# A change to a kernel

A Trainium2 kernel in raw Bass. Each change is traced through the code before it is run; then its result is given, and at the end why.

## The inputs

From the reference program:

~~~python
kernel_name = 'mk_early_fusion_embed_d1_tok_img512_r4_51fb14'
~~~

The reference program's inputs, by name, type and shape:

~~~text
x: float32 [64, 3, 196, 196]
x_txt: int32 [64, 32]
L0_tok_W: float32 [128, 588]
L0_tok_b: float32 [128]
L0_tok_token: float32 [1, 128]
L0_tok_pos: float32 [197, 128]
L0_txt_emb2: float32 [25000, 128]
L0_txt_emb3: float32 [25000, 128]
L0_txt_emb4: float32 [25000, 128]
L0_attn_w: float32 [511]
L0_attn_uv_w: float32 [128, 640]
L0_attn_o_w: float32 [256, 128]
L0_attn_gamma: float32 [2, 128]
L0_attn_beta: float32 [2, 128]
L0_attn_g: float32 []
L0_attn_res_scale: float32 [128]
L0_ffn_gate_w: float32 [8, 128]
L0_ffn_gate_b: float32 [8]
L0_ffn_sw1: float32 [2, 512, 128]
L0_ffn_sb1: float32 [2, 512]
L0_ffn_sw2: float32 [2, 128, 512]
L0_ffn_sb2: float32 [2, 128]
L0_ffn_rw1: float32 [8, 512, 128]
L0_ffn_rb1: float32 [8, 512]
L0_ffn_rw2: float32 [8, 128, 512]
L0_ffn_rb2: float32 [8, 128]
~~~

## The kernel

This version passes the check below. Parts that the changes do not touch are left out, as marked.

~~~python
from collections import namedtuple
from contextlib import ExitStack
import numpy as np
import concourse.bass as bass
from concourse import mybir
FP32 = mybir.dt.float32
FP16 = mybir.dt.float16
I32 = mybir.dt.int32
U32 = mybir.dt.uint32
ALU = mybir.AluOpType
ACT = mybir.ActivationFunctionType
AXX = mybir.AxisListType.X
P = 128
IMGS, CHANNELS, SIDE, GRID = 64, 3, 196, 14
PATCHES = GRID * GRID
PATCH_DIM = CHANNELS * (SIDE // GRID) ** 2
TEXT = 32
SEQ = 1 + PATCHES + TEXT
CHUNKS = ((0, 117), (117, 112))
assert CHUNKS[1][0] + CHUNKS[1][1] == SEQ
PAIRS = IMGS // 2
PAIR_SEQ = 2 * SEQ
PAIR_PATCHES = 2 * PATCHES
NCH = 2 * IMGS
KP, KN = 126, 4
KREST = PATCH_DIM - KP * KN
HID = 128
E_GAU = 256
VOCAB, BASE = 25000, 257
EXPERTS, SHARED, F = 8, 2, 512
NF = F // P
ALL_EXPERTS = EXPERTS + SHARED
W2_AT = ALL_EXPERTS * F
SHARED_W2 = SHARED * F
# ... lines 35 to 41 stand in the diff
TILE_CH = TILE // P
TILES = (2 * TOKENS + EXPERTS * (TILE - 1)) // TILE
WORDS = -(-TILES // 4)
# ... lines 45 to 51 stand in the diff
REGION = TOKENS + TILE
ROW_BUFS = 4
GROUP = 2 * len(CHUNKS) * 2
GROUPS = PAIRS // 2
SPARE = EXPERTS * REGION
SLOT_ROWS = SPARE + TILE
UNUSED = float(1 << 20)
EPS = 1e-5
TINY = 1e-30
Done = namedtuple("Done", "t_out r_out centred exps tagged again_out scattered ws_done top_kept slots_up mid_ready sil t_ready routed lg_read w_late b2_up")
class Own:
    def __init__(self, eng, sem, start=0):
        self.eng, self.sem, self.n = eng, sem, start
    def did(self, instruction):
        instruction.then_inc(self.sem, 1)
        self.n = self.n + 1
    def wait(self):
        self.eng.wait_ge(self.sem, self.n)
def settle(eng):
    eng.nop(nofuse=True)
def pair_loop(eng, step, lo, hi):
    for i in range(lo, hi):
        step(i, i % 2)
def build(nc, xmain, xrest, tokw_main, tokw_rest, txt, tokb, token, pos, emb2, emb3, emb4,
          w_rel, uv_w, o_w, gamma, beta, g, res, gate_w, gate_b, ffn_w, ffn_b1, shared_b2, routed_b2, out):
    x2t_dram = nc.dram_tensor("x2t_dram", [PAIRS, P, PAIR_SEQ], FP32).ap()
    x2r_dram = nc.dram_tensor("x2r_dram", [PAIRS, P, 4, ROW], FP32).ap()
    slots_dram = nc.dram_tensor("slots_dram", [SLOT_ROWS, ROW], FP32).ap()
    y_dram = nc.dram_tensor("y_dram", [2 * TOKENS, HID], FP32).ap()
    with ExitStack() as keep:
# ... lines 82 to 100 left out
        attend, done = embed_and_attend(
            nc, keep, bank, acc, w_shared, w_routed, b1, ident, top8, slot_2nd, tag_2nd, region_at, next_at, ones, b2, shared_col, x_cols, row_bufs, slot_1st,
            xmain, xrest, tokw_main, tokw_rest, txt, tokb, token, pos, emb2, emb3, emb4, w_rel, uv_w, o_w, gamma, beta, g, res,
            gate_w, gate_b, ffn_w, ffn_b1, shared_b2, routed_b2, x2t_dram, x2r_dram, slots_dram)
        experts = experts_and_combine(
            nc, keep, done, bank, acc, w_shared, w_routed, b1, ident, top8, slot_2nd, tag_2nd, region_at, next_at, ones, b2, shared_col, x_cols,
            row_bufs, x2t_dram, x2r_dram, slots_dram, y_dram, out)
# ... lines 108 to 128 left out
def embed_and_attend(nc, keep, bank, acc, w_shared, w_routed, b1, ident, top8, slot_2nd, tag_2nd, region_at, next_at, ones, b2, shared_col,
                     x_cols, row_bufs, slot_1st, xmain, xrest, tokw_main, tokw_rest, txt, tokb, token, pos, emb2, emb3, emb4,
                     w_rel, uv_w, o_w, gamma, beta, g, res, gate_w, gate_b, ffn_w, ffn_b1, shared_b2, routed_b2,
                     x2t_dram, x2r_dram, slots_dram):
    with ExitStack() as ctx:
# ... lines 134 to 201 left out
        rows_again = [space[:, 0:4 * ROW].rearrange("p (c w) -> p c w", w=ROW) for space in (x_space, stage)]
# ... lines 203 to 215 left out
        again_in, tagged = sem("again_in"), sem("tagged")
        again_out = [sem(f"again_out{n}") for n in range(2)]
# ... lines 218 to 231 left out
        xa_ready, xnT_hi, uvw_hi, uvw_ready = sem("xa_ready"), sem("xnT_hi"), sem("uvw_hi"), sem("uvw_ready")
        uav_ready, mid_ready, x2_ready, lg_read = sem("uav_ready"), sem("mid_ready"), sem("x2_ready"), sem("lg_read")
        top_ready, chosen = sem("top_ready"), sem("chosen")
        rows_hi, rows_ready = sem("rows_hi"), sem("rows_ready")
        bn_front, bn_mid, mv_ready, mv2_ready = sem("bn_front"), sem("bn_mid"), sem("mv_ready"), sem("mv2_ready")
        txt_copied, hn_ready, xnT_ready, sil, qk_ready = (
            sem("txt_copied"), sem("hn_ready"), sem("xnT_ready"), sem("sil"), sem("qk_ready"))
        hash_set, esum1, esum_ready = sem("hash_set"), sem("esum1"), sem("esum_ready")
        scaled_ready, residual_ready, t_hi, t_ready = (
            sem("scaled_ready"), sem("residual_ready"), sem("t_hi"), sem("t_ready"))
        var_ready, rstd_ready, scl_ready, shift_ready = sem("var_ready"), sem("rstd_ready"), sem("scl_ready"), sem("shift_ready")
        var2_ready, rstd2_ready, shift2_ready = sem("var2_ready"), sem("rstd2_ready"), sem("shift2_ready")
        ws_hi, ws_done, top_kept = sem("ws_hi"), sem("ws_done"), sem("top_kept")
        b2_zeroed, b2_loaded, b2_up = sem("b2_zeroed"), sem("b2_loaded"), sem("b2_up")
        N_W = 10
        FIRST_BANKS, BANKS_UP = 3, 19
        def block_in_dram(i):
            if i < SHARED_BLOCKS:
                at = i % SHARED * F + i // SHARED * W2_AT
                return ffn_w[:, at:at + F].rearrange("p (f c) -> p f c", c=P)
            part, half = divmod(i - SHARED_BLOCKS, EXPERTS // BLOCK_SLICES)
            first = SHARED + half * BLOCK_SLICES
            at = part // NF * W2_AT + first * F
            return ffn_w[:, at:at + BLOCK_SLICES * F].rearrange("p (e c) -> p e c", c=F)[:, :, part % NF * P:(part % NF + 1) * P]
        def block_on_chip(i, low):
            if i < SHARED_BLOCKS:
                return w_shared[low][:, i * WBLOCK:(i + 1) * WBLOCK]
            part, half = divmod(i - SHARED_BLOCKS, EXPERTS // BLOCK_SLICES)
            return w_routed[low][part][:, half * WBLOCK:(half + 1) * WBLOCK]
# ... lines 261 to 268 stand in the diff
            return isinstance(i, int) and i + 3 >= PAIRS
        def steps(eng, step, end=PAIRS + 4):
            for i in range(-3, end):
                step(i, i % 2, i // 2, i % 4)
        def sync(sp, between):
            def load_x(i, parity):
                sp.dma_start(xin[0:KP, parity, 0:KN, :], xmain[i]).then_inc(x_in[parity], 16)
                sp.dma_start(xin[0:KREST, parity, KN, :], xrest[i]).then_inc(x_in[parity], 16)
            def load_w(i):
                if i > 0:
                    sp.wait_ge(ws_done, i)
                sp.dma_start(wstage, block_in_dram(i)).then_inc(ws_in, 16)
            sp.dma_start(tshi[:, :, :], txt).then_inc(txt_in, 16)
            load_x(0, 0)
            for dst, src in ((tokw[0:KP, 0:KN, :], tokw_main), (tokw[0:KREST, KN, :], tokw_rest)):
                sp.dma_start(dst, src).then_inc(tokw_in, 16)
            for dst, src in ((posb[:, :], pos), (tokbt[:, 0:1], tokb), (tokbt[:, 1:2], token)):
                sp.dma_start(dst, src).then_inc(pos_in, 16)
            load_x(1, 1)
            sp.wait_ge(zeroed, 1)
            for dst, src in ((uvw[:, :], uv_w), (gb[:, 0:2], gamma), (gb[:, 2:4], beta),
                             (gs[:, :], g), (resb[:, :], res), (gatew[:, :], gate_w),
                             (gateb[:, :], gate_b), (ow[:, :, :], o_w)):
                sp.dma_start(dst, src).then_inc(w_in, 16)
            for c, (at, n) in enumerate(CHUNKS):
                sp.dma_start(rel[0:n, c, :], w_rel[at:at + n, :]).then_inc(w_in, 16)
            load_w(0)
            sp.wait_ge(b2_zeroed, 1)
            for n, row in enumerate((0, B2_LO)):
                sp.dma_start(b2_in[row:row + 1, n, :], routed_b2[0:1, :]).then_inc(b2_loaded, 16)
            for s in range(SHARED):
                sp.dma_start(shared_col[:, s:s + 1], shared_b2[0, s:s + 1, :].rearrange("o d -> d o")).then_inc(b2_loaded, 16)
            sp.dma_start(b1[:, :], ffn_b1).then_inc(w_late, 16)
            def store_x2(b, parity, buf):
                sp.wait_ge(rows_ready, b + 1)
                sp.dma_start(x2r_dram[b], rows_1st[:, buf]).then_inc(r_out[buf], 16)
                sp.wait_ge(t_ready, b + 1)
                sp.dma_start(x2t_dram[b], x2T16[:, parity].bitcast(FP32).rearrange("p h n -> p (h n)")
                             ).then_inc(t_out[parity], 16)
            def step(i, p, j, q):
                if exists(i + 5):
                    sp.wait_ge(tok_done, i + 4)
                    load_x(i + 5, (p + 5) % 2)
                if 0 < i < WBLOCKS:
                    load_w(i)
                if exists(i - 1):
                    store_x2(i - 1, 1 - p, (q - 1) % 4)
                k, second = again(i)
# ... lines 317 to 330 stand in the diff
            step(PAIRS, 0, PAIRS // 2, 0)
        def gpsimd(pool):
            pool.memset(rel[:, :, :], 0.0).then_inc(zeroed, 1)
            pool.memset(ident[:, :], 0.0).then_inc(const_p, 1)
            pool.wait_ge(const_p, 1)
            pool.affine_select(out=ident[:, :], in_=ident[:, :], compare_op=ALU.not_equal, fill=1.0,
                               base=0, pattern=[[-1, P]], channel_multiplier=1).then_inc(tables, 1)
            for c, (at, _) in enumerate(CHUNKS):
                pool.iota(token_1st[:, c:NCH:2], pattern=[[2 * SEQ, IMGS]], base=2 * at, channel_multiplier=2,
                          allow_small_or_imprecise_dtypes=True).then_inc(const_p, 1)
                pool.iota(tag_2nd[:, c:NCH:2, 0], pattern=[[2 * SEQ, IMGS]], base=2 * at + 1, channel_multiplier=2,
                          allow_small_or_imprecise_dtypes=True).then_inc(const_p, 1)
            pool.memset(powers[:, :, :], -0.5).then_inc(const_p, 1)
            pool.memset(rows_1st[:, :, :, HID + 1:], 1.0).then_inc(const_p, 1)
            pool.memset(ones[:, :], 1.0).then_inc(const_p, 1)
            pool.memset(until[:, :], -1.0).then_inc(const_p, 1)
            pool.iota(expert_no[:, :], pattern=[[1, EXPERTS]], base=0, channel_multiplier=0,
                      allow_small_or_imprecise_dtypes=True).then_inc(const_p, 1)
            for n in range(EXPERTS // 4):
                for at in (region_at, next_at):
                    pool.iota(at[:, 4 * n:4 * n + 4], pattern=[[REGION, 4]], base=4 * n * REGION, channel_multiplier=0,
                              allow_small_or_imprecise_dtypes=True).then_inc(const_p, 1)
            pool.memset(b2_space[:, 0:2 * B2_COLS], 0.0).then_inc(b2_zeroed, 1)
            pool.wait_ge(const_p, 14)
            pool.affine_select(out=until[:, :], in_=until[:, :], compare_op=ALU.is_ge, fill=0.0, base=0,
                               pattern=[[-1, P]], channel_multiplier=1).then_inc(tables, 1)
            pool.wait_ge(hashed, 1)
            def gather_text(grp):
                if not (isinstance(grp, int) and grp == 0):
# ... lines 360 to 365 left out
                for n, table in enumerate((emb2, emb3)):
                    pool.indirect_dma_start(
                        out=emb[:, n, :], out_offset=None, in_=table,
                        in_offset=bass.IndirectOffsetOnAxis(ap=hash_now[:, n:n + 1], axis=0)).then_inc(emb_in, 16)
            def gather_last(grp):
                pool.indirect_dma_start(
                    out=emb[:, 2, :], out_offset=None, in_=emb4,
                    in_offset=bass.IndirectOffsetOnAxis(ap=hash_now[:, 2:3], axis=0)).then_inc(emb_in, 16)
            def sum_text(grp):
                pool.wait_ge(emb_in, 48 * (grp + 1))
                if not (isinstance(grp, int) and grp == 0):
                    pool.wait_ge(txt_done, grp)
                pool.tensor_tensor(esum[:, :], emb[:, 0, :], emb[:, 1, :], ALU.add).then_inc(esum1, 1)
                pool.wait_ge(esum1, grp + 1)
                pool.tensor_tensor(esum[:, :], esum[:, :], emb[:, 2, :], ALU.add).then_inc(esum_ready, 1)
            def split_w(i):
                pool.wait_ge(ws_hi, i + 1)
                pool.tensor_tensor(block_on_chip(i, 1), stage[:, 0:WBLOCK], block_on_chip(i, 0),
                                   ALU.subtract).then_inc(ws_done, 1)
            def scatter_rows(b, g, buf, chunks=range(4)):
                pool.wait_ge(slots_up, g + 1)
                pool.wait_ge(rows_ready, b + 1)
                settle(pool)
                for c in chunks:
                    m = CHUNKS[c % 2][1]
                    at = buf % 2 * 4 + c
                    pool.indirect_dma_start(
                        out=slots_dram, in_=rows_1st[0:m, buf, c, :], in_offset=None,
                        out_offset=bass.IndirectOffsetOnAxis(ap=slot_1st[0:m, buf // 2, at:at + 1], axis=0)
                    ).then_inc(scattered[buf], 16)
            def scatter_again(k, half):
                pool.wait_ge(tagged, k + 1)
# ... lines 398 to 406 stand in the diff
                if n == 0:
                    pool.wait_ge(b2_loaded, 64)
                    pool.tensor_tensor(shared_col[:, 0:1], shared_col[:, 0:1], shared_col[:, 1:2], ALU.add).then_inc(b2_up, 1)
                elif n == 1:
                    pool.tensor_copy(b2[:, :], b2_in[:, 0, :]).then_inc(b2_up, 1)
                elif n == 2:
                    pool.tensor_copy(b2_low[:, :], b2_in[:, 1, :]).then_inc(b2_up, 1)
                elif n == 3:
                    pool.tensor_tensor(b2_low[:, :], b2_in[:, 1, :], b2_low[:, :], ALU.subtract).then_inc(b2_up, 1)
                elif n == 4:
                    pool.tensor_tensor(b2[:, :], b2[:, :], b2_low[:, :], ALU.add).then_inc(b2_up, 1)
            def keep_top(b):
                pool.wait_ge(top_ready, 8 * (b + 1))
                settle(pool)
                pool.tensor_copy(top8[:, bass.ds(4 * b, 4), :], mx8[:, :, :]).then_inc(top_kept, 1)
            def front_powers(n, parity):
                pool.wait_ge(var_ready, 2 * n + 2)
                if reaches(n, 2):
                    pool.wait_ge(xa_ready, n - 1)
                pool.tensor_tensor(rstd[:, parity], var[:, :, :], powers[:, :, :], ALU.pow).then_inc(rstd_ready, 1)
            def mid_powers(i):
                pool.wait_ge(var2_ready, i + 1)
                if reaches(i, 1):
                    pool.wait_ge(x2_ready, i)
                pool.tensor_tensor(rstd2[:, :], var2[:, :], powers[:, 0, :], ALU.pow).then_inc(rstd2_ready, 1)
            def step(i, p, j, q):
                last_ahead = p == 0 and (not isinstance(j, int) or 0 <= j + 2 < IMGS // 4)
                text_ahead = p == 1 and (not isinstance(j, int) or 0 <= j + 3 < IMGS // 4)
# ... lines 435 to 448 left out
                k, half = again(i - 1)
                if k is not None:
                    scatter_again(k, half)
# ... lines 452 to 464 left out
        def vector(dve, between):
# ... lines 466 to 512 left out
            def halves_low(b, buf):
                dve.wait_ge(rows_hi, b + 1)
                dve.tensor_tensor(rows_16[:, buf, :, HID:2 * HID], x2_rows[:, :, :], rows_16[:, buf, :, 0:HID],
# ... lines 516 to 524 left out
            def norm_stats(k, src, stats, mv, sem, done):
# ... lines 526 to 532 left out
                last.then_inc(done, 1)
# ... lines 534 to 628 left out
            def slots(g, half, used):
                dve.wait_ge(placed, g + 1)
                if not (isinstance(g, int) and g < 2):
                    for n in range(2):
                        dve.wait_ge(scattered[2 * half + n], used)
# ... lines 634 to 642 left out
                dve.wait_ge(routed, 3 * g + 3)
                with nc.allow_low_precision(reason="each sum has one whole number below 2**24 and zeros"):
                    dve.reduce_sum(slot_2nd[:, bass.ds(GROUP * g, GROUP)], picked[:, :, 1, :], axis=AXX)
                    dve.reduce_sum(slot_1st[:, half, :], picked[:, :, 0, :], axis=AXX).then_inc(slots_up, 1)
            def step(i, p, j, q):
                if exists(i + 1):
                    residual(i + 1, 1 - p)
                if exists(i):
                    gate(i, 0, p)
                if exists(i + 3):
                    assemble(i + 3, 1 - p)
                if not reaches(i, -2):
                    uvw_low()
                if exists(i):
                    gate(i, 1, p)
                if exists(i + 2):
                    front_scales(i + 2, p)
                    front_norm(i + 2, p)
                if exists(i - 1):
                    x2_low(i - 1, 1 - p)
                for img in range(2):
                    if exists(i + 1):
                        scores(i + 1, img)
                if exists(i + 2):
                    xnT_low(i + 2, p)
                if exists(i - 1):
                    halves_low(i - 1, (q - 1) % 4)
                if exists(i - 1):
# ... lines 671 to 677 stand in the diff
                if p == 1 and exists(i - 3):
                    slots(j - 1, (q // 2 + 1) % 2, 64 * ((j - 1) // 2) if isinstance(j, int) else 32 * j - (64 if q == 1 else 32))
                if exists(i):
                    middle(i)
                    mid_variance(i)
                if exists(i + 3):
                    front_stats(i + 3, 1 - p)
                    front_variance(i + 3)
                if exists(i) and i < PAIRS - 2:
                    mid_shift(i)
            def uvw_low():
                dve.wait_ge(uvw_hi, 1)
                dve.wait_ge(tables, 2)
                dve.scalar_tensor_tensor(out=uvw16[:, 1, :], in0=uvw[:, :], scalar=gs[:, 0:1], in1=uvw16[:, 0, :],
                                         op0=ALU.mult, op1=ALU.subtract).then_inc(uvw_ready, 1)
                dve.tensor_copy(gate16[:, 0, :], gatew[:, :]).then_inc(uvw_ready, 1)
                dve.wait_ge(uvw_ready, 2)
                dve.tensor_tensor(gate16[:, 1, :], gatew[:, :], gate16[:, 0, :], ALU.subtract).then_inc(uvw_ready, 1)
            own.wait()
            steps(dve, step, PAIRS - 1)
            b = PAIRS - 1
            gate(b, 0, 1)
            mid_shift(b - 1)
            gate(b, 1, 1)
            middle(b)
            mid_variance(b)
            x2_low(b - 1, 0)
            halves_low(b - 1, (b - 1) % ROW_BUFS)
            mid_shift(b)
            top(b - 1, 0)
            slots(GROUPS - 2, 0, 16 * (b - 3))
# ... lines 709 to 715 left out
            slots(GROUPS - 1, 1, 16 * (b - 3))
            between(dve, 3)
        def scalar(act, between):
# ... lines 719 to 721 left out
            act.activation(uvw16[:, 0, :], uvw[:, :], ACT.Copy, scale=gs[:, 0:1]).then_inc(uvw_hi, 1)
            def copy_text(grp):
# ... lines 724 to 726 left out
                act.activation(hT[:, :, :, 1 + PATCHES:SEQ],
                               tr1_bank[:, 0:P].rearrange("p (s i n) -> p s i n", s=2, i=2),
                               ACT.Copy).then_inc(txt_copied, 1)
            def copy_h(n, parity):
# ... lines 731 to 733 left out
                act.activation(hn[:, parity], tr1_bank[:, :].rearrange("p (c d) -> p c d", c=4),
                               ACT.Copy).then_inc(hn_ready, 1)
            def copy_xnT(n, parity):
# ... lines 737 to 739 left out
                act.activation(xnT[:, parity, 0, :], tr2_bank[:, 0:PAIR_SEQ], ACT.Copy).then_inc(xnT_hi, 1)
# ... lines 741 to 771 left out
            def second_norm(b, buf):
                if reaches(b, ROW_BUFS):
                    act.wait_ge(r_out[buf], 4 * (b - buf))
                    act.wait_ge(scattered[buf], 16 * (b - buf))
                act.activation(rows_1st[:, buf, :, HID:HID + 1], token_1st[:, bass.ds(4 * b, 4)].rearrange("p (c o) -> p c o", o=1),
                               ACT.Copy)
# ... lines 778 to 785 left out
            def halves_hi(b, buf):
                act.wait_ge(x2_ready, b + 1)
                act.activation(rows_16[:, buf, :, 0:HID], x2_rows[:, :, :], ACT.Copy).then_inc(rows_hi, 1)
            def columns_hi(b, parity):
# ... lines 790 to 793 left out
                act.activation(x2T16[:, parity, 0, :], tr2_bank[:, 0:PAIR_SEQ], ACT.Copy).then_inc(t_hi, 1)
            def weights_hi(i):
                act.wait_ge(ws_in, 16 * (i + 1))
                act.activation(block_on_chip(i, 0), stage[:, 0:WBLOCK], ACT.Copy).then_inc(ws_hi, 1)
            def step(i, p, j, q):
                if exists(i + 1):
                    uv(i + 1, 1 - p, 0)
                if exists(i - 1):
                    second_norm(i - 1, (q - 1) % 4)
                    if not drains(i):
                        columns_hi(i - 1, 1 - p)
                k, second = again(i - 1)
                if k is not None and not second:
                    tag_again(k)
                if exists(i + 1):
                    uv(i + 1, 1 - p, 1)
                    uv(i + 1, 1 - p, 2)
                if exists(i - 1) and drains(i):
                    columns_hi(i - 1, 1 - p)
                if exists(i - 1):
                    halves_hi(i - 1, (q - 1) % 4)
                if exists(i + 2):
                    scaled_rows(i + 2, p)
                if exists(i + 3) and p == 1:
                    copy_text(j + 2)
                if exists(i + 2):
                    copy_xnT(i + 2, p)
                if exists(i + 3):
                    copy_h(i + 3, 1 - p)
                if exists(i + 1):
                    uv(i + 1, 1 - p, 3)
# ... lines 825 to 838 stand in the diff
            columns_hi(b - 1, 0)
            halves_hi(b - 1, (b - 1) % ROW_BUFS)
            second_norm(b, b % ROW_BUFS)
            halves_hi(b, b % ROW_BUFS)
            between(act, 0)
            columns_hi(b, 1)
            between(act, 1)
        def tensor(pe, between):
            def text(grp):
                pe.wait_ge(esum_ready, grp + 1)
                if not (isinstance(grp, int) and grp == 0):
                    pe.wait_ge(hn_ready, 2 * grp)
                pe.transpose(tr1_bank[:, 0:P], esum[:, :], ident[:, :]).then_inc(txt_done, 1)
            def patches(n, parity, j):
                pe.wait_ge(x_in[parity], 16 * (n - parity) + 32)
                if reaches(n, 1):
                    pe.wait_ge(hT_ready, n)
                if reaches(n, 5):
                    pe.wait_ge(lg_read, n - 4)
                if parity == 1 and reaches(n, 7):
                    pe.wait_ge(routed, 3 * j - 4)
                for k in range(KN + 1):
                    rows = KP if k < KN else KREST
                    last = pe.matmul(tokb_bank[:, 0:PAIR_PATCHES], tokw[0:rows, k, :], xin[0:rows, parity, k, :],
                                     start=k == 0, stop=k == KN)
                last.then_inc(tok_done, 1)
            def to_rows(n, parity, grp):
                pe.wait_ge(hT_ready, n + 1)
# ... lines 867 to 869 left out
                for img in range(2):
                    for c, (at, rows) in enumerate(CHUNKS):
# ... lines 872 to 875 left out
            def to_columns(src, done):
                for img in range(2):
                    for c, (at, rows) in enumerate(CHUNKS):
                        last = pe.transpose(tr2_bank[:, img * SEQ + at:img * SEQ + at + rows],
                                            src[0:rows, 2 * img + c, :], ident[0:rows, 0:rows])
                last.then_inc(done, 1)
# ... lines 882 to 886 left out
            def x2_columns(b, buf):
# ... lines 888 to 890 left out
            def logits(b, parity):
# ... lines 892 to 897 left out
                for img in range(2):
                    for c, (at, rows) in enumerate(CHUNKS):
# ... lines 900 to 921 left out
            def uv(i, parity, r):
# ... lines 923 to 930 left out
                if r < 3:
                    at = 2 * E_GAU if r == 0 else (r - 1) * P
                    for n, (w, x) in enumerate(parts):
                        last = pe.matmul(dst[:, 0:PAIR_SEQ], uvw16[:, w, at:at + P], xnT[:, parity, x, :],
                                         start=n == 0, stop=n == 2)
                else:
                    for c, (at, rows) in enumerate(CHUNKS):
                        at += (r - 3) * SEQ
                        for n, (w, x) in enumerate(parts):
# ... lines 940 to 942 left out
            def qk(i, img):
# ... lines 944 to 946 left out
                for c, (at, rows) in enumerate(CHUNKS):
# ... lines 948 to 951 left out
            def av(i, img):
                pe.wait_ge(kern_ready, 2 * i + img + 1)
                pe.wait_ge(sil, 5 * i + 5)
                for e in range(2):
                    for c, (at, rows) in enumerate(CHUNKS):
# ... lines 957 to 960 left out
            def project(i, img):
# ... lines 962 to 964 left out
                for c, (at, rows) in enumerate(CHUNKS):
# ... lines 966 to 1029 left out
    done = Done(t_out, r_out, centred, exps, tagged, again_out, scattered, ws_done, top_kept, slots_up, mid_ready, sil, t_ready, routed, lg_read, w_late, b2_up)
    return {"sync": sync, "gpsimd": gpsimd, "vector": vector, "scalar": scalar, "tensor": tensor}, done
class SharedExperts:
    NG = SHARED * NF
    NJ = NG // 2
    def __init__(self, nc, keep, tag, first, count, flip, up_bank, down_bank, acc, w_shared, b1, out_bias, ident, x_cols, gel, hid, y_cols,
# ... lines 1036 to 1038 left out
        self.first, self.count, self.flip, self.acc, self.x2t_dram = first, count, flip, acc, x2t_dram
        (self.w_hi, self.w_lo), self.b1, self.out_bias, self.ident = w_shared, b1, out_bias, ident
        self.x_cols, self.gel, self.hid, self.y_cols = x_cols, gel, hid, y_cols
        self.up_bank, self.down_bank, self.before = up_bank, down_bank, before
        self.after = after
# ... lines 1044 to 1064 left out
    def load(self, eng, k, parity):
        if not (isinstance(k, int) and k < 2):
            eng.wait_ge(self.up_done, self.NG * (k - 1))
        eng.dma_start(self.x_cols[:, parity].bitcast(FP32).rearrange("p h n -> p (h n)"), self.x2t_dram[self.first + k]
# ... lines 1069 to 1085 left out
    def split(self, dve, k, parity, j):
        half = (parity + self.flip) % 2
# ... lines 1088 to 1090 left out
        hi, lo = self.hid[:, half, 0, 2 * j:2 * j + 2, :], self.hid[:, half, 1, 2 * j:2 * j + 2, :]
# ... lines 1092 to 1098 left out
    def down(self, pe, k, j, img=None):
        half = (k + self.flip) % 2
# ... lines 1101 to 1105 left out
        at = self.span(img)
        dst = self.result(k, img)[:, at]
        for f in (2 * j, 2 * j + 1):
            w = slice(SHARED_W2 + f * P, SHARED_W2 + (f + 1) * P)
            hi, lo = self.hid[:, half, 0, f, at], self.hid[:, half, 1, f, at]
# ... lines 1111 to 1119 left out
        at = self.span(img)
        act.activation(self.y_cols[:, at], self.result(k, img)[:, at], ACT.Identity, bias=self.out_bias).then_inc(self.y_copied, 1)
    def turn(self, pe, k, img=None):
        pe.wait_ge(self.y_copied, self.past + k + 1 + (img or 0))
        dst = self.result(k, img)
        for i in range(2) if img is None else (img,):
            for c, (at, n) in enumerate(CHUNKS):
# ... lines 1127 to 1129 left out
    def accumulate(self, dve, k, img=None):
        dve.wait_ge(self.turned, self.past + k + 1 + (img or 0))
        at, n = (0, 4) if img is None else (2 * img, 2)
        first = 4 * (self.first + k) + at
        part = self.acc[:, first:first + n, :]
        dve.tensor_tensor(part, part, self.result(k, img)[:, at * HID:(at + n) * HID].rearrange("p (c d) -> p c d", c=n),
                          ALU.add).then_inc(self.acc_done, 1)
def experts_and_combine(nc, keep, done, bank, acc, w_shared, w_routed, b1, ident, top8, slot_2nd, tag_2nd, region_at, next_at, ones, b2, shared_col,
                        x_cols, row_bufs, x2t_dram, x2r_dram, slots_dram, y_dram, out):
# ... lines 1139 to 1141 left out
    with ExitStack() as ctx:
# ... lines 1143 to 1176 left out
        slots_16 = slots_dram.bitcast(FP16)
# ... lines 1178 to 1180 left out
        up_bank = ((bank[1], bank[3]), (bank[4], bank[7]))
        set_up, own_s = sem("set_up"), sem("own_s")
        centred, exps, tagged = done.centred, done.exps, done.tagged
        tags_up, tables_up = sem("tags_up"), sem("tables_up")
        scratch_up, scaled, filled = sem("scratch_up"), sem("scaled"), sem("filled")
        rows_in = [sem(f"rows_in{n}") for n in range(ROWS_BUFS)]
        scattered = [sem(f"scattered{n}") for n in range(ROWS_BUFS)]
        fill_out = sem("fill_out")
        tile_in = [sem(f"tile_in{n}") for n in range(TILE_BUFS)]
        up_done, down_done = sem("rup_done"), sem("rdown_done")
        gel_ready, hid_hi, hid_ready = sem("rgel_ready"), sem("rhid_hi"), sem("rhid_ready")
        y_ready, row_set = sem("y_ready"), sem("row_set")
        y_out = [sem(f"y_out{n}") for n in range(Y_TILES)]
        y_in = [sem(f"y_in{n}") for n in range(Y_BUFS)]
        summed = [sem(f"summed{n}") for n in range(Y_BUFS)]
        added, stored = sem("added"), sem("stored")
        early = SharedExperts(nc, keep, "a", 0, EARLY_PAIRS, EARLY_PAIRS % 2, up_bank[0] + up_bank[1], down_bank, acc, w_shared, b1, shared_col[:, 0:1], ident, x_cols,
                              gel_s, hid_s, y_cols, x2t_dram, before=done)
        late = SharedExperts(nc, keep, "b", EARLY_PAIRS, LATE_PAIRS, 1, up_bank[0] + up_bank[1], down_bank, acc, w_shared, b1, shared_col[:, 0:1], ident, x_cols,
                             gel_s, hid_s, y_cols, x2t_dram, after=early)
        NG, NJ = SharedExperts.NG, SharedExperts.NJ
        N_SET = 2
        y_v = y_dram.rearrange("(b i s k) d -> b s i (k d)", i=2, s=SEQ, k=2)
        out_v = out.rearrange("(b i) s d -> b s i d", i=2)
        def spread(ap, n):
            return ap.rearrange("p (o e) -> p o e", o=1).to_broadcast([P, n, EXPERTS])
        def repeat(ap, n):
            return ap.rearrange("p (c o) -> p c o", o=1).to_broadcast([P, n, EXPERTS])
        def reaches(t, n):
            return not (isinstance(t, int) and t < n)
        def combined(k, half):
            slot, first = 2 * k + half, 4
            per = (PAIRS - 2) / (2 * LATE_PAIRS - first)
            return range(int(per * max(slot - first, 0)), int(per * max(slot - first + 1, 0)))
        def uses(n, bufs, total):
            return len(range(n, total, bufs))
        class Experts:
            def __init__(self, eng):
                self.eng = eng
            def load(self, j):
                self.word = self.eng.value_load(experts_word[0:1, bass.ds(j, 1)], min_val=0, max_val=EXPERTS ** 6 - 1)
                self.known = {}
            def of(self, n, unit):
                if (n, unit) not in self.known:
                    at, to = 3 * (n + 2), unit.bit_length() - 1
                    moved = self.word >> (at - to) if at >= to else self.word * 2 ** (to - at)
                    self.known[n, unit] = self.eng.snap(moved & ((EXPERTS - 1) * unit), min_val=0, max_val=(EXPERTS - 1) * unit)
                return self.known[n, unit]
        def of_expert(table, at, unit, n, chosen):
            return table[:, at:at + (EXPERTS - 1) * unit + n][:, bass.ds(chosen, n)]
        def tiles(eng, step):
# ... lines 1232 to 1238 stand in the diff
        def sync(sp):
            def load_rows(n):
                b = n % ROWS_BUFS
                if n >= ROWS_BUFS:
                    sp.wait_ge(scattered[b], 64 * (n // ROWS_BUFS))
                else:
                    sp.wait_ge(done.scattered[b], 64 * PAIRS // ROW_BUFS)
                    sp.wait_ge(done.r_out[b], 16 * PAIRS // ROW_BUFS)
                sp.dma_start(rows_s[:, b], x2r_dram[AGAIN + n]).then_inc(rows_in[b], 16)
            def fill_tail(e):
                at = sp.value_load(fill_at[0:1, e:e + 1], min_val=0, max_val=SPARE)
                sp.dma_start(slots_dram[bass.ds(at, TILE), :].rearrange("(c p) w -> p c w", p=P),
                             fill[:, :, :]).then_inc(fill_out, 16)
            def load_tile(t):
                b = t % TILE_BUFS
                at = sp.value_load(tile_base[0:1, t:t + 1], min_val=0, max_val=SPARE)
                if t >= TILE_BUFS:
                    sp.wait_ge(up_done, 2 * (t - TILE_BUFS + 1))
                    sp.wait_ge(row_set, t - TILE_BUFS + 1)
                    sp.wait_ge(y_ready, t - TILE_BUFS + 1)
                sp.dma_start(xT[:, b], slots_16[bass.ds(at, TILE), 0:2 * HID], transpose=True).then_inc(tile_in[b], 16)
                sp.dma_start(tags[:, b], slots_dram[bass.ds(at, TILE), HID:].rearrange("(c p) w -> p c w", p=P)
                             ).then_inc(tile_in[b], 16)
            def load_y(i):
                b = i % Y_BUFS
                if i == 0:
                    sp.wait_ge(scratch_up, 1)
                for c, (at, n) in enumerate(CHUNKS):
                    sp.dma_start(y[0:n, b, :, c, 0:HID], y_v[i, at:at + n, :, 0:HID]).then_inc(y_in[b], 16)
            def store(i):
                sp.wait_ge(added, i + 1)
                for c, (at, n) in enumerate(CHUNKS):
                    sp.dma_start(out_v[i, at:at + n], acc[0:n, 4 * i:4 * i + 4, :].rearrange("p (i c) d -> p i c d", c=2)[:, :, c, :]
                                 ).then_inc(stored, 16)
            for n in range(PAIRS - AGAIN):
                load_rows(n)
                if n == ROWS_BUFS - 1:
                    sp.wait_ge(filled, 2)
                    sp.dma_start(slots_dram[SPARE:SPARE + TILE, :].rearrange("(c p) w -> p c w", p=P),
                                 fill[:, :, :]).then_inc(fill_out, 16)
                if 12 <= n < 12 + EXPERTS:
                    sp.wait_ge(tables_up, 3)
                    fill_tail(n - 12)
# ... lines 1282 to 1288 stand in the diff
                    sp.wait_ge(early.up_done, NG * EARLY_PAIRS)
                    late.load(sp, 0, 0)
                    late.load(sp, 1, 1)
            for s in range(Y_TILES):
                sp.wait_ge(y_out[s], 16 * TILE_CH * uses(s, Y_TILES, TILES))
            for i in range(Y_BUFS):
                load_y(i)
            for i in range(PAIRS):
                store(i)
                if i + Y_BUFS < PAIRS:
                    load_y(i + Y_BUFS)
            sp.wait_ge(stored, 32 * PAIRS)
        def gpsimd(pool):
            pool.memset(fill[:, :, :], 0.0).then_inc(filled, 1)
            pool.wait_ge(filled, 1)
            pool.memset(fill[:, :, HID:HID + 1], UNUSED).then_inc(filled, 1)
            pool.iota(tile_no[:, :], pattern=[[1, TILES]], base=0, channel_multiplier=0,
                      allow_small_or_imprecise_dtypes=True).then_inc(set_up, 1)
            pool.memset(zeros[:, :], 0.0).then_inc(set_up, 1)
            def scatter_rows(n):
                b = n % ROWS_BUFS
                pool.wait_ge(tagged, AGAIN + n + 1)
                for c in range(4):
                    m = CHUNKS[c % 2][1]
                    at = 4 * (AGAIN + n) + c
                    pool.indirect_dma_start(
                        out=slots_dram, in_=rows_s[0:m, b, c, :], in_offset=None,
                        out_offset=bass.IndirectOffsetOnAxis(ap=slot_2nd[0:m, at:at + 1], axis=0)
                    ).then_inc(scattered[b], 16)
            def scatter_y(t):
# ... lines 1319 to 1321 left out
                for c in range(TILE_CH):
                    pool.indirect_dma_start(
                        out=y_dram, in_=y_sb[:, s, c, :], in_offset=None,
                        out_offset=bass.IndirectOffsetOnAxis(ap=y_row[:, s, c:c + 1], axis=0),
                        bounds_check=2 * TOKENS - 1, oob_is_err=False).then_inc(y_out[s], 16)
            def sum_y(i):
                b = i % Y_BUFS
                pool.wait_ge(y_in[b], 32 * (i // Y_BUFS + 1))
                for c, (at, n) in enumerate(CHUNKS):
                    pool.dma_start(y[0:n, b, :, c, 0:HID], y_v[i, at:at + n, :, HID:], accum_op=ALU.add).then_inc(summed[b], 16)
            for n in range(PAIRS - AGAIN):
# ... lines 1333 to 1339 left out
        def scalar_between(act, part):
            if part == 0:
                act.wait_ge(done.w_late, 16)
                for f in range(4):
                    early.gelu(act, 0, f)
            else:
                for f in range(4, NG):
                    early.gelu(act, 0, f)
                act.wait_ge(done.t_out[0], 32)
# ... lines 1349 to 1351 left out
                act.wait_ge(done.b2_up, B2_STEPS)
                early.copy_out(act, 0)
                act.wait_ge(done.t_out[1], 32)
                early.load(act, 3, 1)
        def scalar(act):
            act.wait_ge(centred, 2)
            act.activation(expd, expd, ACT.Exp).then_inc(exps, 1)
            for parity in range(2):
                act.wait_ge(done.t_out[parity], 16 * PAIRS // 2)
            def tag_rows(n, b):
                act.wait_ge(rows_in[b], 4 * (n - b) + 16)
                at = 4 * (AGAIN + n)
                act.activation(rows_s[:, b, :, HID:], tag_2nd[:, at:at + 4, :], ACT.Copy).then_inc(tagged, 1)
            def pair(i):
                def due(slot):
                    return range(1 + 7 * slot // 8, 1 + 7 * (slot + 1) // 8)
                for f in range(NG):
                    early.gelu(act, i, f)
                    if f % 4 == 2:
                        for n in due(2 * i - 4 + f // 4):
                            if n < PAIRS - AGAIN:
                                tag_rows(n, n % ROWS_BUFS)
                early.copy_out(act, i - 1)
                if i + 2 < EARLY_PAIRS:
# ... lines 1376 to 1378 left out
            for i in range(2, EARLY_PAIRS):
                pair(i)
            def out_y(t, s8):
# ... lines 1382 to 1384 left out
                for c in range(TILE_CH):
                    last = act.activation(y_sb[:, s8, c, :], down_bank[s8 % 2][:, c * HID:(c + 1) * HID], ACT.Copy,
                                          scale=tags[:, s8, c, 1:2])
                last.then_inc(y_ready, 1)
            def gelu(t, s8, e, half):
                act.wait_ge(up_done, 2 * t + half + 1)
                if reaches(t, 2):
                    act.wait_ge(hid_ready, t - 1)
                for f in (2 * half, 2 * half + 1):
                    act.activation(gel[:, s8 % 2, f, :], up_bank[s8 % 2][half][:, (f % 2) * TILE:(f % 2 + 1) * TILE],
# ... lines 1395 to 1405 left out
            early.copy_out(act, EARLY_PAIRS - 1)
            act.wait_ge(early.hid_ready, NJ * EARLY_PAIRS)
# ... lines 1408 to 1410 left out
            def scale_y(i):
                act.wait_ge(summed[i % Y_BUFS], 32 * (i // Y_BUFS + 1))
                for c in range(4):
                    part = y[:, i % Y_BUFS, c // 2, c % 2, 0:HID]
                    last = act.activation(part, part, ACT.Copy, scale=weight_1st[:, 4 * i + c:4 * i + c + 1])
                last.then_inc(scaled, 1)
            for k in range(LATE_PAIRS):
# ... lines 1418 to 1426 left out
                if k + 2 < LATE_PAIRS:
# ... lines 1428 to 1430 left out
            for img in range(2):
                late.copy_out(act, LATE_PAIRS - 1, img)
# ... lines 1433 to 1439 left out
        def vector(dve):
# ... lines 1441 to 1448 left out
            dve.wait_ge(done.top_kept, PAIRS)
# ... lines 1450 to 1454 left out
            dve.tensor_copy(tag_2nd[:, 4 * AGAIN:, 1], expd[:, 4 * AGAIN:, 1]).then_inc(tags_up, 1)
# ... lines 1456 to 1459 left out
            dve.wait_ge(done.slots_up, GROUPS)
# ... lines 1461 to 1485 left out
            pair_loop(dve, pair, 6, EARLY_PAIRS)
            early.accumulate(dve, EARLY_PAIRS - 2)
# ... lines 1488 to 1492 left out
            def split(t, s8):
# ... lines 1494 to 1497 left out
                else:
                    dve.wait_ge(early.down_done, EARLY_PAIRS - (1 if t < 3 else 0))
# ... lines 1500 to 1502 left out
            def step(t, s8, four):
                split(t, s8)
                y_rows(t, s8)
                if t == 0:
                    early.accumulate(dve, EARLY_PAIRS - 1)
            tiles(dve, step)
            def add_y(i):
                dve.wait_ge(scaled, i + 1)
                if i >= EARLY_PAIRS:
                    dve.wait_ge(late.acc_done, i - EARLY_PAIRS + 1 + (i == PAIRS - 1))
# ... lines 1513 to 1516 left out
            for k in range(LATE_PAIRS):
# ... lines 1518 to 1526 left out
            late.accumulate(dve, LATE_PAIRS - 2)
            add_y(PAIRS - 2)
            for img in range(2):
                late.accumulate(dve, LATE_PAIRS - 1, img)
# ... lines 1531 to 1538 left out
        def tensor_between(pe, part):
            if part == 0:
                pe.wait_ge(done.ws_done, SHARED_BLOCKS)
# ... lines 1542 to 1549 left out
        def tensor(pe):
            def pair(i, parity):
                tensor_pair(pe, i, parity)
            pair_loop(pe, pair, 2, EARLY_PAIRS)
# ... lines 1554 to 1565 left out
            def down(t, s8, n):
# ... lines 1567 to 1571 left out
                else:
                    pe.wait_ge(early.acc_done, EARLY_PAIRS)
# ... lines 1574 to 1587 left out
            def step(t, s8, four):
# ... lines 1589 to 1594 left out
                if t == 0:
                    early.turn(pe, EARLY_PAIRS - 1)
# ... lines 1597 to 1601 left out
            pe.wait_ge(done.t_ready, PAIRS)
            pe.wait_ge(done.lg_read, PAIRS)
            pe.wait_ge(done.slots_up, GROUPS)
            pe.wait_ge(done.ws_done, WBLOCKS)
            pe.wait_ge(done.b2_up, B2_STEPS)
            early.down(pe, EARLY_PAIRS - 1, 0)
            early.turn(pe, EARLY_PAIRS - 2)
            early.down(pe, EARLY_PAIRS - 1, 1)
            for j in range(2, NJ):
                early.down(pe, EARLY_PAIRS - 1, j)
            pe.wait_ge(early.gel_ready, NG * EARLY_PAIRS)
# ... lines 1613 to 1621 left out
            for k in range(1, LATE_PAIRS):
# ... lines 1623 to 1628 left out
            for j in range(NJ):
                late.down(pe, LATE_PAIRS - 1, j, 0)
            late.turn(pe, LATE_PAIRS - 2)
            for j in range(NJ):
                late.down(pe, LATE_PAIRS - 1, j, 1)
            for img in range(2):
                late.turn(pe, LATE_PAIRS - 1, img)
# ... lines 1636 to 1689 left out
~~~

## The check

Each version is built for the chip and then run in the instruction-level simulator with its race detector on. The run must end, and the outputs must be finite and agree with the reference within bounds. A version can fail by a data race, a semaphore race, a deadlock, NaN or inf, wrong values, a read of memory that it has not written, or a refusal by the build. The simulator fills memory that was never written with NaN and refuses most reads of bytes that still belong to an earlier tile.

## Change 1, to the kernel above

~~~diff
--- before.py
+++ after.py
@@ -35,7 +35,8 @@
 BLOCK_SLICES = 4
 WBLOCK = BLOCK_SLICES * P
 SHARED_BLOCKS = 2 * SHARED * NF // BLOCK_SLICES
-AGAIN, AGAIN_AT = 6, 18
+AGAIN_STEPS = ((11, 0), (14, 0), (17, 0), (20, 1), (22, 0), (24, 1), (26, 0), (28, 1))
+AGAIN = len(AGAIN_STEPS)
 WBLOCKS = 2 * ALL_EXPERTS * NF // BLOCK_SLICES
 TOKENS = IMGS * SEQ
 TILE = 256
@@ -45,7 +46,7 @@
 B2_LO = 32
 B2_COLS = EXPERTS * HID
 B2_STEPS = 5
-EARLY_PAIRS = 18
+EARLY_PAIRS = 17
 LATE_PAIRS = PAIRS - EARLY_PAIRS
 LOGITS_AT = PAIR_PATCHES
 ROW = HID + 2
@@ -261,8 +262,14 @@
         def exists(n):
             return not isinstance(n, int) or 0 <= n < PAIRS
         def again(i):
-            k, second = divmod(i - AGAIN_AT, 2)
-            return (k, second) if 0 <= k < AGAIN else (None, second)
+            for k, (at, buf) in enumerate(AGAIN_STEPS):
+                if i - at in (0, 1):
+                    return k, i - at
+            return None, 0
+        def again_buf(k):
+            return AGAIN_STEPS[k][1]
+        def again_uses(k):
+            return sum(buf == again_buf(k) for at, buf in AGAIN_STEPS[:k])
         def reaches(n, k):
             return not isinstance(n, int) or n >= k
         def drains(i):
@@ -317,14 +324,14 @@
                 if k is not None and not second:
                     load_again(k)
             def load_again(k):
-                if k == 1:
+                if again_buf(k) == 1 and again_uses(k) == 0:
                     sp.wait_ge(ws_done, WBLOCKS)
                 if k > 0:
                     sp.wait_ge(tagged, k)
-                if k > 1:
-                    sp.wait_ge(again_out[k % 2], 64 * (k // 2))
+                if again_uses(k) > 0:
+                    sp.wait_ge(again_out[again_buf(k)], 64 * again_uses(k))
                 sp.wait_ge(r_out[k % ROW_BUFS], 16 * (k // ROW_BUFS + 1))
-                sp.dma_start(rows_again[k % 2], x2r_dram[k]).then_inc(again_in, 16)
+                sp.dma_start(rows_again[again_buf(k)], x2r_dram[k]).then_inc(again_in, 16)
             steps(sp, step, PAIRS - 1)
             between(sp)
             step(PAIRS - 1, 1, PAIRS // 2 - 1, 3)
@@ -398,9 +405,9 @@
                 for c in (2 * half, 2 * half + 1):
                     m = CHUNKS[c % 2][1]
                     pool.indirect_dma_start(
-                        out=slots_dram, in_=rows_again[k % 2][0:m, c, :], in_offset=None,
+                        out=slots_dram, in_=rows_again[again_buf(k)][0:m, c, :], in_offset=None,
                         out_offset=bass.IndirectOffsetOnAxis(ap=slot_2nd[0:m, 4 * k + c:4 * k + c + 1], axis=0)
-                    ).then_inc(again_out[k % 2], 16)
+                    ).then_inc(again_out[again_buf(k)], 16)
             def sum_biases(n):
                 if n > 0:
                     pool.wait_ge(b2_up, n)
@@ -671,7 +678,7 @@
                     top(i - 1, 1 - p)
                 if p == 0 and exists(i - 2):
                     choose(j - 1)
-                if i == AGAIN_AT - 2:
+                if i == AGAIN_STEPS[0][0] - 2:
                     dve.wait_ge(top_kept, AGAIN)
                     dve.tensor_tensor(tag_2nd[:, 0:4 * AGAIN, 1], top8[:, 0:4 * AGAIN, 1], top8[:, 0:4 * AGAIN, 0],
                                       ALU.subtract).then_inc(centred, 1)
@@ -825,14 +832,14 @@
                     uv(i + 1, 1 - p, 4)
                 if 0 <= i < WBLOCKS:
                     weights_hi(i)
-                if i == AGAIN_AT - 1:
+                if i == AGAIN_STEPS[0][0] - 1:
                     act.wait_ge(centred, 1)
                     act.activation(tag_2nd[:, 0:4 * AGAIN, 1], tag_2nd[:, 0:4 * AGAIN, 1], ACT.Exp).then_inc(exps, 1)
             def tag_again(k):
                 if k == 0:
                     act.wait_ge(exps, 1)
                 act.wait_ge(again_in, 16 * (k + 1))
-                act.activation(rows_again[k % 2][:, :, HID:], tag_2nd[:, 4 * k:4 * k + 4, :], ACT.Copy).then_inc(tagged, 1)
+                act.activation(rows_again[again_buf(k)][:, :, HID:], tag_2nd[:, 4 * k:4 * k + 4, :], ACT.Copy).then_inc(tagged, 1)
             steps(act, step, PAIRS - 1)
             b = PAIRS - 1
             second_norm(b - 1, (b - 1) % ROW_BUFS)
@@ -1232,7 +1239,7 @@
             for t in range(TILES):
                 step(t, t % 8, t // 4)
         def sync_between(sp):
-            sp.wait_ge(done.again_out[0], 64 * uses(0, 2, AGAIN))
+            sp.wait_ge(done.again_out[0], 64 * sum(buf == 0 for at, buf in AGAIN_STEPS))
             for k in range(2):
                 sp.wait_ge(done.t_out[k], 16)
                 early.load(sp, k, k)
@@ -1282,7 +1289,7 @@
             sp.wait_ge(fill_out, 16 * (EXPERTS + 1))
             for b in range(ROWS_BUFS):
                 sp.wait_ge(scattered[b], 64 * uses(b, ROWS_BUFS, PAIRS - AGAIN))
-            sp.wait_ge(done.again_out[1], 64 * uses(1, 2, AGAIN))
+            sp.wait_ge(done.again_out[1], 64 * sum(buf == 1 for at, buf in AGAIN_STEPS))
             for t in range(TILES):
                 load_tile(t)
                 if t == TILE_BUFS - 1:
~~~

### Trace

1. The hunks, in order.
   - `AGAIN_STEPS` replaces `AGAIN, AGAIN_AT = 6, 18`. `AGAIN` becomes 8.
   - `EARLY_PAIRS` goes from 18 to 17, so `LATE_PAIRS` goes from 14 to 15.
   - `again` becomes a table search, with new helpers `again_buf` and `again_uses`.
   - `load_again` takes its buffer and its `again_out` count from the table.
   - `scatter_again` uses the table's buffer and semaphore.
   - The vector `centred` step moves from i=16 to i=9 and covers 32 columns.
   - The scalar `exps` step moves from i=17 to i=10, and `tag_again` uses the table's buffer.
   - The two late waits on `again_out[0]` and `again_out[1]` count table entries.

2. Does `again` ever name two k at once? The pairs are 11-12, 14-15, 17-18, 20-21, 22-23, 24-25, 26-27 and 28-29. They are disjoint and in order. `steps` is a Python `range`, so i is an int, and `again(-3)` returns `(None, 0)`. Scalar tags at `again(i - 1)` with half 0, so i = 12, 15, 18, 21, 23, 25, 27, 29, and its last step is 30. Eight tags are made.

3. Are the buffer counts right? Buffer 0 serves k=0,1,2,4,6 and buffer 1 serves k=3,5,7. `again_uses` gives k=1: 1, k=2: 2, k=4: 3, k=6: 4, k=5: 1, k=7: 2. Each use adds four scatters of 16, which is 64. Load k=1 at sync step 14 waits for 64, supplied by Pool at steps 12 and 13. Load k=7 at 28 waits for 128 on buffer 1, supplied through step 26. The final waits are 320 and 192, equal to 5 and 3 uses. The counts agree.

4. Can the weight staging be overwritten? `rows_again[1]` lies on `stage`. Its first use is k=3 at step 20, and `again_buf(k) == 1 and again_uses(k) == 0` makes sync wait `ws_done` at `WBLOCKS` = 20. The last `load_w` is i=19. The old k=1 also waited there at step 20. That one is ordered by the semaphore.

5. Is `x_space` free at step 11 instead of 18? Its allocation is in omitted lines. The printed waits for k=0 are only `r_out[0]` at 16, plus whatever `load_w(11)` implies through `ws_done`. On the far side, `sync_between` waits `again_out[0]` before `early.load`. No printed writer of that space falls in steps 11 to 17, so this stays a modest unknown.

6. Do slots and tags exist in time? `slots(g)` runs at vector step 2g+3, so g=0 at 3 and g=3 at 9. Pool uses k=0 at step 12, and k=7 (g=3) at 29. At vector step 9, `dve.wait_ge(top_kept, AGAIN)` needs 8 copies, for pairs 0 to 7. `top(7)` was issued at vector step 8, so vector has already supplied what `keep_top(7)` waits for. Scalar's `centred` wait at 10 follows, and `tag_again(0)` waits `exps`. Pool's exact place for `keep_top` is in omitted lines; nothing printed makes a cycle.

7. Does the second phase adapt to `AGAIN` = 8? `load_rows` runs n = 0..23 and `fill_tail` n = 12..19, all inside. `due(slot)` with i = 2..16 has slots 0 to 29 and reaches n = 26, so n = 1..23 are covered; n = 0 is not in the printed part of this loop in either version. `tagged` reaches 8 before the phase, and Pool waits `AGAIN + n + 1`.

8. Does an odd `EARLY_PAIRS` break halves? `early` gets flip 17 % 2 = 1, so its last pair k=16 uses half (16+1) % 2 = 1. Before, k=17 with flip 0 also gave half 1. The boundary with the routed tiles keeps its half. What k=0 meets in half 1 during the hand-over, and how `result` picks a bank, is in omitted lines.

9. `LATE_PAIRS` = 15 also feeds `combined`, whose body the diff does not alter:
   `per = (PAIRS - 2) / (2 * LATE_PAIRS - first)`, with `first` = 4.
   Before: 30 / 24 = 1.25, exact in binary. The last slot, 27, ended at `int(1.25 * 24)` = 30, so the pairs were 0..29. Pair 30 is then named by `add_y(PAIRS - 2)`.
   Now: 30 / 26 = 15/13, not exact. Does the last end, `int(per * 26)` for slot 29, still give 30?

10. Work the rounding. Doubles in [1, 2) are spaced 2^-52. Mod 13, 2^12 is 1, so 2^52 is 2^4 = 3, and 15 · 2^52 leaves 2 · 3 = 6. Since 6 < 6.5, the quotient rounds down by 6/13 of 2^-52. Times 26, the exact product is 30 − 12 · 2^-52. Doubles in [16, 32) are spaced 16 · 2^-52, so the product lies 12 units from 30 and 4 units from the next lower double. It rounds to 29.999999999999996, and `int` gives 29.

11. So the ranges of `combined` end at 28 and pair 29 is named by no slot. The loop bodies calling it are omitted, but `for k in range(LATE_PAIRS)` stands on both scalar and vector, and the explicit `add_y(PAIRS - 2)` after the vector loop shows that the loop must cover exactly 0..29.

12. Follow the loss. Each `scale_y` adds 1 to `scaled`, and each `add_y(i)` waits `scaled` at i + 1. With pairs 0..28, 30 and 31, `scaled` ends at 31. `add_y(31)` needs 32, which nothing supplies. Independently, sync's `store(i)` runs for all 32 pairs and waits `added` at i + 1; at most 31 `added` increments can exist, so `store(31)` never starts and `stored` never reaches its total. Vector and sync stand for ever.

13. Weighing: the table, buffer counts and tags close. `x_space` at step 11 and the flipped first half are possible races in unseen lines. The missing pair 29 is arithmetic, certain on every schedule if the late loops use `combined` as its name and signature indicate. The forecast is a run that does not end, with waits on `scaled` and `added` unmet near the tail.

Verdict before the run: it deadlocks (chance of passing: 6 in 100).

### Result

The version deadlocked.

~~~text
DeadlockException: Deadlock detected!
simulate(): machine quiescent with 5 timeline(s) still parked — deadlock:
  Core 0: DVE is stuck at I-11233 (EventSemaphore, just before kernel.py:1521): scaled (Sem194) is 31 and must be >= 32. Everything found on this core that adds to it has run; ACT I-18967 (Activation, kernel.py:1422) is the last in program order.
  Core 0: PE is stuck at I-35355 (EventSemaphore, just after kernel.py:1135): barrier_Pool_Activation_PE_DVE_SP_release (Sem97) is 0 and must be >= 1. PL I-35362 (EventSemaphore) would add 4, but comes 1 instruction after I-35361, where PL is stuck.
  Core 0: SP is stuck at I-3622 (DMACopy, kernel.py:1278): added (Sem238) is 30 and must be >= 31. DVE I-11234 (TensorTensor, kernel.py:1521) would add 1, but comes 1 instruction after I-11233, where DVE is stuck.
  Core 0: ACT is stuck at I-35353 (EventSemaphore, just after kernel.py:1128): barrier_Pool_Activation_PE_DVE_SP_release (Sem97) is 0 and must be >= 1. PL I-35362 (EventSemaphore) would add 4, but comes 1 instruction after I-35361, where PL is stuck.
  Core 0: PL is stuck at I-35361 (EventSemaphore, just after kernel.py:1338): barrier_Pool_Activation_PE_DVE_SP_gather (Sem96) is 2 and must be >= 4. SP I-35358 (Drain, just after kernel.py:1278) would add 1, but comes 5 instructions after I-3622, where SP is stuck; 1 more instruction would add to it.
~~~

## Trying a fix

Steps 9 to 12 found it. DVE holds `scaled` (Sem194) at 31 against 32, and SP holds `added` (Sem238) at 30 against 31. The repair must make the ranges of `combined` end at 30; whole-number division does so for any `LATE_PAIRS`.

~~~diff
--- before.py
+++ after.py
@@ -1218,6 +1218,6 @@
         def combined(k, half):
             slot, first = 2 * k + half, 4
-            per = (PAIRS - 2) / (2 * LATE_PAIRS - first)
-            return range(int(per * max(slot - first, 0)), int(per * max(slot - first + 1, 0)))
+            total, spans = PAIRS - 2, 2 * LATE_PAIRS - first
+            return range(total * max(slot - first, 0) // spans, total * max(slot - first + 1, 0) // spans)
         def uses(n, bufs, total):
             return len(range(n, total, bufs))
~~~

Slot 29 now ends at 30 * 26 // 26 = 30, and each slot starts where the previous one ended, so pairs 0 to 29 are each named once. Pair 29 needs `late.acc_done` at 13, likely reached in the last loop pass. Pair 14 moves one slot earlier, because the float end at 13 spans also fell short of 15. The remaining risk is a race in the tail that the deadlock hid; it weighs little, since the run got this far. Chance of passing: 88 in 100.

The patched version passed the check.

The run confirms that exact ends close the loss, and it raised no race on `x_space` or in the tail; the patched version was not run on a chip. The patch cures the fault and keeps the whole change. Pair 14 alone changes slot, from 17 to 16. "for any `LATE_PAIRS`" is too wide: the divisor `2 * LATE_PAIRS - first` must be positive, so at least 3. The pass in which pair 29 is added is a guess at left-out lines.

## Why change 1 failed

A range cut into slots covers all its items only if its last end, after `int`, is the number of items, and `int` of a rounded quotient multiplied back can fall one short. The rule comes from the code's arithmetic. The passing kernel held the same lines; 14 late pairs gave 30 / 24 = 1.25, exact in binary. A chip would be harmed too (not run): the wait is in the program and nothing left adds to the semaphore.

The trace in hindsight. The forecast was right. Step 10 decided it: the remainder 6 and the distances of 12 and 4 units recount correctly to 29. The "only" in step 5 is too narrow, since at step 11 sync also waits on `tok_done`, `rows_ready` and `t_ready` before `load_again(0)`.

Step 12 is looser than it could be: its ceiling of 31 on `added` holds, but with `add_y(31)` blocked the count is 30, so sync already stops in `store(30)`. `store(29)` passed, counting the increment of `add_y(30)`.

Step 11 rested on left-out loop bodies; the reported counts bear it out. Steps 5 and 8 left open the earlier use of `x_space` and the flipped half. The patched version keeps both, since only `combined` differs, and the check raised nothing there; for the chip that is not run.

To carry over. When a change alters a constant that divides work into slots, recompute the last boundary of every range built as `int(float * n)`: a quotient that was exact before may round down and drop the last item, leaving counted waits short.
